# A change to a kernel

A Trainium2 kernel in raw Bass. Each change is traced through the code before it is run; then its result is given, and at the end why.

## The inputs

From the reference program:

~~~python
kernel_name = 'mk_gnn_preln_d1_gnn_r8_7d2c9c'
~~~

The reference program's inputs, by name, type and shape:

~~~text
x: float32 [6250, 128]
src: int32 [100000]
dst: int32 [100000]
edge_type_8: int32 [100000]
node_type_8: int32 [6250]
L0_gnn_Wk: float32 [2, 8, 128, 128]
L0_gnn_Wq: float32 [2, 8, 128, 128]
L0_gnn_Wv: float32 [2, 8, 128, 128]
L0_gnn_Wa: float32 [2, 8, 128, 128]
L0_gnn_pri: float32 [2, 8, 8]
L0_gnn_Watt: float32 [2, 8, 8, 16, 16]
L0_gnn_Wmsg: float32 [2, 8, 8, 16, 16]
L0_gnn_skip: float32 [2, 8]
L0_gnn_ln_g: float32 [2, 128]
L0_gnn_ln_b: float32 [2, 128]
L0_gnn_Wff: float32 [128, 128]
L0_gnn_bff: float32 [128]
~~~

## The kernel

This version passes the check below. Parts that the changes do not touch are left out, as marked.

~~~python
import concourse.bass as bass
from concourse import mybir
from contextlib import ExitStack
F32 = mybir.dt.float32
BF16 = mybir.dt.bfloat16
I32 = mybir.dt.int32
ALU = mybir.AluOpType
ACT = mybir.ActivationFunctionType
AX = mybir.AxisListType
P = 128
N = 6250
E = 100000
D = 128
H = 8
HS = D // H
TN = 8
# ... lines 17 to 22 left out
G = 14
GH = G * H
B = 56
U = 4
T = B * G
# ... lines 28 to 44 left out
def constants(nc, sb, sem, weights):
# ... lines 46 to 52 left out
    c["before"] = sb("before", [P, P])
    c["ones"] = sb("ones", [P, P])
    c["tile_mask"] = sb("tile_mask", [GH, G])
    c["head_of_row"] = sb("head_of_row", [GH, H])
# ... lines 57 to 59 left out
    c["number_i"], c["number"] = sb("number_i", [P, 1], I32), sb("number", [P, 1])
    made, copied = sem("constants_made"), sem("constants_copied")
    with nc.Block() as block:
        @block.sync
        def _(sp):
            sp.wait_ge(cleared, 2 * L)
            with nc.allow_non_contiguous_dma(reason="small weights, once"):
                for l in range(L):
# ... lines 68 to 72 left out
                    for hd in range(H):
                        sp.dma_start(c["pri"][l][hd * HS:(hd + 1) * HS, :],
                                     weights["pri"][l, hd:hd + 1, :].to_broadcast([HS, R])).then_inc(c["relations_in"], 16)
        @block.gpsimd
        def _(pool):
# ... lines 78 to 89 left out
            g.affine_select(out=c["tile_mask"][:, :], in_=one[0:GH, 0:G], compare_op=ALU.is_ge, fill=0.0,
# ... lines 91 to 97 left out
        def _(dve):
# ... lines 99 to 102 left out
            nc.vector.tensor_copy(c["number"][:, :], c["number_i"][:, :]).then_inc(copied, 1)
            nc.vector.tensor_copy(c["row"][:, :], c["type_iota_i"][:, :]).then_inc(copied, 1)
            nc.vector.tensor_copy(c["type_iota"][:, :], c["type_iota_i"][:, 0:TN]).then_inc(copied, 1)
            nc.vector.tensor_reduce(c["head_of_row"][:, :],
                                    c["ident"][0:GH, 0:GH].rearrange("p (g h) -> p h g", h=H),
                                    axis=AX.X, op=ALU.add).then_inc(copied, 1)
    return c
def edge_lists(nc, sem, dst, src, etype, edge_dst, edge_key, unsorted):
# ... lines 111 to 114 left out
    with ExitStack() as st:
        sb = lambda n, s, d=F32: st.enter_context(nc.sbuf_tensor(n, s, d))
# ... lines 117 to 120 left out
        with nc.Block() as block:
# ... lines 122 to 135 left out
            def _(dve):
# ... lines 137 to 143 left out
                v.scalar_tensor_tensor(out=srcs[:, :], in0=srcs[:, :], scalar=float(R), in1=rels[:, :],
                                       op0=ALU.mult, op1=ALU.add).then_inc(keyed, 1)
# ... lines 146 to 156 left out
def edge_sort(nc, c, sem, edge_dst, edge_key, unsorted, slots):
    s = Signals(sem, "sort")
    C1, C2 = 10, 6
    with ExitStack() as st:
        sb = lambda n, sh, d=F32: st.enter_context(nc.sbuf_tensor(f"s_{n}", sh, d))
        dst, key = sb("dst", [P, T], I32), sb("key", [P, T], I32)
        dstf, number = sb("dstf", [P, T]), sb("number", [P, T])
        after, diag, same = sb("after", [P, P]), sb("diag", [P, P]), sb("same", [P, P])
        zero, count, run = sb("zero", [P, NT]), sb("count", [P, NT]), sb("run", [P, NT])
        col, rank, total, held, place = (sb(n, [P, 1]) for n in ("col", "rank", "total", "held", "place"))
# ... lines 167 to 175 left out
        with nc.Block() as block:
# ... lines 177 to 189 left out
            def _(dve):
                v = nc.vector
                def chain(at):
# ... lines 193 to 199 left out
                with where_unsorted(dve):
                    then = chain(0)
# ... lines 202 to 206 left out
                    with dve.Fori(0, T) as t:
                        dve.wait_ge(s["go"], t * 3 + 1)
                        then = chain(t * C1 + 4)
                        then(v.tensor_copy(col[:, :], dstf[:, bass.ds(t, 1)]))
                        then(v.tensor_copy(idx[:, :], dst[:, bass.ds(t, 1)]))
                        then(v.tensor_scalar(diag[:, :], c["ident"][:, :], col[:, 0:1], None, ALU.mult))
                        dve.wait_ge(s["pe"], t + 1)
                        then(v.tensor_scalar(same[:, :], ps[:, :], col[:, 0:1], None, ALU.is_equal))
                        then(v.reduce_sum(total[:, :], same[:, :], axis=AX.X))
                        then(v.tensor_tensor(same[:, :], same[:, :], after[:, :], ALU.mult))
# ... lines 217 to 219 left out
                        then(v.tensor_copy(number[:, bass.ds(t, 1)], rank[:, :]))
                        then(v.tensor_tensor(total[:, :], total[:, :], held[:, :], ALU.add), wait=False)
                    then = chain(4 + T * C1)
# ... lines 223 to 227 left out
                    with dve.Fori(0, T) as t:
                        dve.wait_ge(s["go"], (t + T) * 3 + 2)
                        then = chain(t * C2 + (4 + T * C1 + 3))
                        then(v.tensor_copy(idx[:, :], dst[:, bass.ds(t, 1)]))
                        then(v.tensor_copy(key_c[:, :], key[:, bass.ds(t, 1)]))
                        then(v.tensor_copy(rank[:, :], number[:, bass.ds(t, 1)]))
# ... lines 234 to 245 left out
                    nc.tensor.matmul(ps1[:, :], c["before"][:, :], run[:, NT - 1:NT], start=True, stop=True).then_inc(s["pe"], 1)
            @block.gpsimd
            def _(pool):
# ... lines 249 to 252 left out
                with where_unsorted(pool):
                    pool.wait_ge(s["slots"], 16)
                    ready()
                    with pool.Fori(0, T) as t:
# ... lines 257 to 261 left out
                        g.indirect_dma_start(out=slots[:, :], out_offset=at(idx), in_=total[:, :], in_offset=None).then_inc(s["put"], 16)
# ... lines 263 to 280 left out
def edge_tables(nc, c, sem, x, ntype, edge_dst, edge_key, tab, scratch):
    s = Signals(sem, "tables")
    with ExitStack() as st:
        sb = lambda n, sh, d=F32: st.enter_context(nc.sbuf_tensor(n, sh, d))
# ... lines 285 to 299 left out
        lrb = sb("e_lrb", [GH, B, P])
# ... lines 301 to 304 left out
        ends_, size, tiles_, upto, shift_ = (sb(f"e_{n}", [P, TN]) for n in ("ends", "size", "tiles", "upto", "shift"))
# ... lines 306 to 311 left out
        ps_before, ps_all = (st.enter_context(nc.psum_tensor(f"e_ps_{n}", [P, 512], F32)) for n in ("before", "all"))
# ... lines 313 to 317 left out
        with nc.Block() as block:
            @block.sync
            def _(sp):
# ... lines 321 to 324 left out
                sp.dma_start(scratch["rows"].rearrange("(p t) d -> p t d", t=TT), blank[:, :, :].to_broadcast([P, TT, XW])).then_inc(s["blanked"], 16)
                sp.dma_start(scratch["q"].rearrange("(p t) d -> p t d", t=NT), zero_q[:, :, :].to_broadcast([P, NT, D])).then_inc(s["blanked"], 16)
# ... lines 327 to 347 left out
                for to, of in ((tab["new"], scratch["new"]), (tab["pass"], scratch["pas"])):
                    sp.dma_start(to[:, :], of.rearrange("(p w) -> p w", p=1).to_broadcast([H, T])).then_inc(s["rows_in"], 16)
                rank_d = scratch["rank"].rearrange("(b g o e) -> g o b e", g=G, e=P, o=1)
                for g in range(G):
                    sp.dma_start(lrb[g * H:(g + 1) * H, :, :], rank_d[g].to_broadcast([H, B, P])).then_inc(s["lrb_in"], 16)
# ... lines 353 to 355 left out
            def _(dve):
# ... lines 357 to 378 left out
                then(v.tensor_tensor(r3, c3, c3[:, :, 0:1].to_broadcast([Q, K7, P]), ALU.subtract))
                then(v.tensor_scalar(new_f[:, :], s3[:, :, 0], -BIG, None, ALU.mult))
                v.tensor_copy(rank_b[:, :], rank[:, :]).then_inc(s["rank16"], 1)
                did(v.scalar_tensor_tensor(out=pas_f[:, :], in0=r3[:, :, P - 1], scalar=-BIG, in1=new_f[:, :],
                                           op0=ALU.mult, op1=ALU.add))
# ... lines 384 to 390 left out
                def by_kind():
# ... lines 392 to 396 left out
                    def per_kind(a):
                        return a[:, :].rearrange("p (k o) -> p k o", o=1).to_broadcast([P, TN, NT])
                    flat = lambda a: a[:, :, :].rearrange("p k t -> p (k t)")
                    then(v.tensor_tensor(one_of[:, :, :], nt_i[:, :].rearrange("p (o t) -> p o t", o=1).to_broadcast([P, TN, NT]),
# ... lines 401 to 411 left out
                    then(v.tensor_tensor_scan(upto[:, :], tiles_[:, :], tiles_[:, :], 0.0, ALU.add, ALU.max))
                    then(v.tensor_tensor(shift_[:, :], upto[:, :], tiles_[:, :], ALU.subtract))
                    then(v.scalar_tensor_tensor(out=shift_[:, :], in0=shift_[:, :], scalar=float(P), in1=ends_[:, :], op0=ALU.mult, op1=ALU.subtract))
# ... lines 415 to 418 left out
                    then(v.tensor_tensor(order["at"][:, :, :], order["at"][:, :, :], one_of[:, :, :], ALU.mult))
                    then(v.reduce_sum(place[:, :], order["at"][:, :, :].rearrange("p k t -> p t k"), axis=AX.X))
                    then(v.tensor_scalar(astray[:, :], nt_i[:, :], float(TN), AWAY, ALU.is_equal, ALU.mult))
# ... lines 422 to 425 left out
                    then(v.tensor_tensor(reached[:, :, :], tile_n[:, :].rearrange("p (t o) -> p t o", o=1).to_broadcast([P, TT, TN]),
                                         upto[:, :].rearrange("p (o k) -> p o k", o=1).to_broadcast([P, TT, TN]), ALU.is_ge))
# ... lines 428 to 430 left out
                    then(v.tensor_tensor(tab["type"][:, :, :], kind[:, :].rearrange("p (t o) -> p t o", o=1).to_broadcast([P, TT, TN]),
                                         c["type_iota"][:, :].rearrange("p (o k) -> p o k", o=1).to_broadcast([P, TT, TN]), ALU.is_equal))
                def hots(b, u, i):
                    if i is not None:
                        dve.wait_ge(s["counted"], b - 1)
                    v.tensor_tensor(hot_lo[u][:, :, :], row_b[:, :].rearrange("p (o e) -> p o e", o=1).to_broadcast([P, G, P]),
                                    lo_t[:, bass.ds(b * G, G)].rearrange("p (g o) -> p g o", o=1).to_broadcast([P, G, P]),
# ... lines 438 to 456 left out
                then(v.tensor_tensor(pre[:, :], pre[:, :], has[:, :], ALU.mult))
# ... lines 458 to 464 left out
                did(v.tensor_scalar(tab["seam"][:, :, 1:P], tab["seam"][:, :, 1:P], -BIG, None, ALU.mult))
                dve.wait_ge(s["rows_in"], 48)
                then(v.tensor_scalar(tab["through"][:, :], tab["pass"][:, :], 0.0, None, ALU.is_equal))
                did(v.tensor_scalar(tab["apart"][:, :], tab["through"][:, :], -1.0, 1.0, ALU.mult, ALU.add))
# ... lines 469 to 513 left out
            def _(pool):
# ... lines 515 to 525 left out
                def offsets(b, u, i):
                    if i is not None:
                        pool.wait_ge(s["hot_hi"], b - 1)
                    g.tensor_tensor(off_hi[u][:, :, :], row_b[:, 0:NT].rearrange("p (o e) -> p o e", o=1).to_broadcast([P, G, NT]),
                                    hi_t[:, bass.ds(b * G, G)].rearrange("p (g o) -> p g o", o=1).to_broadcast([P, G, NT]),
# ... lines 531 to 544 left out
def node_stage(nc, c, s, own, spent, l, tab, scratch, acc, weights, out):
# ... lines 546 to 555 left out
        before = l if signals is not ag_in else l - 1
# ... lines 557 to 560 left out
    with ExitStack() as st:
        sb = lambda n, sh, d=F32: st.enter_context(nc.sbuf_tensor(f"n{l}_{n}", sh, d))
# ... lines 563 to 603 left out
        with nc.Block(no_gpsimd_drain=True) as block:
# ... lines 605 to 628 left out
            def _(dve):
                v = nc.vector
                regs = {n: [dve.alloc_register(f"dve_{n}{l}_{k}") for k in range(4)] for n in ("kind", "kind_a")}
                if not first:
# ... lines 633 to 641 left out
                    v.tensor_tensor(by_type[:, :, :], tab["type"][:, :, :],
                                    skip[:, :].rearrange("p (o t) -> p o t", o=1).to_broadcast([P, TT, TN]), ALU.mult).then_inc(s["by_type"], 1)
# ... lines 644 to 648 left out
                if not last:
                    dve.wait_ge(c["relations_in"], 16 * 3 * H * L)
                    v.tensor_scalar(pri[:, :], pri[:, :], float(HS) ** -0.5, None, ALU.mult).then_inc(s["pri"], 1)
                    dve.wait_ge(s["pri"], 1)
                    v.tensor_tensor(bd[0][:, :, :], bd[0][:, :, :],
                                    pri[:, :].rearrange("p (r o) -> p r o", o=1).to_broadcast([P, R, 2 * HS]),
                                    ALU.mult).then_inc(s["built"], 1)
# ... lines 656 to 673 left out
                def residual(i):
                    dve.wait_ge(rows_in[i // TL], 16)
                    v.tensor_tensor(h[:, i, :], h[:, i, :], gain_in[:, :], ALU.mult).then_inc(s["h_gain"], 1)
# ... lines 677 to 686 left out
                def mix(i):
                    u = i % 2
                    dve.wait_ge(s["differ"], i + 1)
                    v.scalar_tensor_tensor(out=h[:, i, :], in0=act_out[u][:, :], scalar=al[:, i:i + 1], in1=h[:, i, :],
                                           op0=ALU.mult, op1=ALU.add).then_inc(s["mix"], 1)
# ... lines 692 to 710 left out
                def inverses(k):
                    four = slice(4 * k, 4 * k + 4)
                    dve.wait_ge(s["root"], k + 1)
                    v.reciprocal(rstd[:, four], var[:, four]).then_inc(s["rstd"], 1)
                    if first:
                        dve.wait_ge(s["rstd"], k + 1)
                        v.scalar_tensor_tensor(out=off[:, four], in0=mean_var[:, four, 0], scalar=-1.0, in1=rstd[:, four],
                                               op0=ALU.mult, op1=ALU.mult).then_inc(s["off"], 1)
                def normalise(i):
# ... lines 720 to 724 left out
                    v.tensor_scalar(norm[i % NQ][:, :], h[:, i, :], mean_var[:, i, 0:1], rstd[:, i:i + 1],
                                    ALU.subtract, ALU.mult).then_inc(s["norm"], 1)
# ... lines 727 to 776 left out
            def _(act):
# ... lines 778 to 780 left out
                if not first:
                    load(skip[:, :], weights["skip"][l - 1:l, :].to_broadcast([P, TN]), s["w_small"])
# ... lines 783 to 786 left out
                if last:
                    load(gain_in[:, :], weights["ln_g"][l - 2:l - 1, :].to_broadcast([P, D]), s["w_small"])
                    load(shift_in[:, :], weights["ln_b"][l - 2:l - 1, :].to_broadcast([P, D]), s["w_small"])
                    load(bff[:, :], weights["bff"].rearrange("(o d) -> o d", o=1).to_broadcast([P, D]), s["w_small"])
# ... lines 791 to 927 left out
                        pe.wait_ge(s["y"], i)
                    t.matmul(ps_out[:, 0:D], ht[i % 2][:, :], wff[:, :], start=True, stop=True).then_inc(s["y_ps"], 1)
                def step(i):
                    if real(i) and not last:
                        relate(i)
                    if real(i + 1):
                        turn_rows(i + 1)
                    if real(i + 7) and not first:
                        linear(i + 7)
                    if real(i + 1):
                        if last:
                            finish(i + 1)
                        else:
                            project(i + 1)
                    if real(i + 8) and not first:
                        turn_sums(i + 8)
                over(step)
            @block.gpsimd
            def _(pool):
                g = nc.gpsimd
                at = lambda ap, i: bass.IndirectOffsetOnAxis(ap=ap[:, i:i + 1], axis=0)
                def gather(i):
                    if i == 0:
                        pool.wait_ge(s["blank"], AG)
                        for u in range(4):
                            pool.wait_ge(a_out[u], 16 * len(range(u, GROUPS, 4)))
                    if i >= AG:
                        pool.wait_ge(s["ag_ps"], i - AG + 1)
                    g.indirect_dma_start(out=ag[i % AG][:, :], out_offset=None, in_=scratch["agg"][:, :], in_offset=at(tab["slot"], i),
                                         bounds_check=NP - 1, oob_is_err=False).then_inc(ag_in[i % AG], 16)
                def put_q(i):
                    if first and i % TL == 0:
                        pool.wait_ge(s["index"], 2 * (i // TL + 1))
                    pool.wait_ge(s["q_sb"], i + 1)
                    g.indirect_dma_start(out=scratch["q"][:, :], out_offset=at(tab["slot"], i), in_=q_sb[i % NQ][:, :], in_offset=None,
                                         bounds_check=NP - 1, oob_is_err=False).then_inc(q_put[i % NQ], 16)
                def put_kv(i):
                    pool.wait_ge(s["kv_a"], 2 * i + 2)
                    pool.wait_ge(s["kv_v"], 2 * i + 2)
                    g.indirect_dma_start(out=scratch["kv"].rearrange("(n r) d -> n (r d)", r=R), out_offset=at(tab["id"], i),
                                         in_=kv[i % KV][:, :, :, :].rearrange("p r a d -> p (r a d)"), in_offset=None,
                                         bounds_check=N - 1, oob_is_err=False).then_inc(kv_put[i % KV], 16)
                def put_out(i):
                    pool.wait_ge(s["y"], i + 1)
                    g.indirect_dma_start(out=out[:, :], out_offset=at(tab["id"], i), in_=y[i % NQ][:, :], in_offset=None,
                                         bounds_check=N - 1, oob_is_err=False).then_inc(q_put[i % NQ], 16)
                if not first:
                    for i in range(AG - 1):
                        gather(i)
                def step(i):
                    if real(i + 7 + AG) and not first:
                        gather(i + 7 + AG)
                    if real(i + 1) and not last:
                        put_q(i + 1)
                    if real(i):
                        if last:
                            put_out(i)
                        else:
                            put_kv(i)
                over(step)
                for u in range(NQ):
                    pool.wait_ge(q_put[u], count(q_put, u, len(range(u, TT, NQ))))
                if not last:
                    for u in range(KV):
                        pool.wait_ge(kv_put[u], count(kv_put, u, len(range(u, TT, KV))))
def edge_stage(nc, c, s, rows_in, spent, l, tab, scratch, acc):
    q_in = [s[f"q_in{u}"] for u in range(2)]
    ranks_in = [s[f"ranks_in{u}"] for u in range(2)]
    EARLY = 8
    FOUR = 4
    NF = -(-G // FOUR)
    AHEAD = 2 * U
    fours = [range(FOUR * k, min(G, FOUR * (k + 1))) for k in range(NF)]
    with ExitStack() as st:
        sb = lambda n, sh, d=F32: st.enter_context(nc.sbuf_tensor(f"g{l}_{n}", sh, d))
        pb = lambda n, sh: st.enter_context(nc.psum_tensor(f"g{l}_{n}", sh, F32))
        ids = [sb(f"ids{u}", [P, U * G], I32) for u in range(2)]
        rows = [sb(f"rows{j}", [P, G, 2 * D]) for j in range(U)]
        qw = [sb(f"qw{u}", [P, G, D]) for u in range(2)]
        rank_row = [sb(f"rank_row{u}", [P, G * P], BF16) for u in range(2)]
# ... lines 1008 to 1014 stand in the diff
        below, grown, part, share = (sb(n, [H, 2, G]) for n in ("below", "grown", "part", "share"))
        whole = sb("whole", [H, G])
        seam = sb("seam", [GH, P + 1], BF16)
        same = sb("same", [GH, P + 1], BF16)
        scale = [sb(f"scale{u}", [P, 2, G]) for u in range(2)]
        gained = [sb(f"gained{u}", [P, 1]) for u in range(2)]
        ps_q = [pb(f"ps_q{u}", [P, FOUR, D]) for u in range(2)]
        ps_hot = [pb(f"ps_hot{u}", [P, FOUR, P]) for u in range(2)]
# ... lines 1023 to 1028 stand in the diff
            for j in range(U):
                body(0, j, j)
            with engine.Fori(1, count // U) as i:
                for j in range(U):
                    body(i, j, i * U + j)
            if after:
                after()
        def in_flight(i, j, b):
            whole_ = isinstance(b, int)
            return tuple(None if whole_ and not 0 <= b - n < B else (b - n, (j - n) % U) for n in range(3))
        def early(b, n):
            return isinstance(b, int) and b < n
        def windows(engine, regs, b, g):
            if g % 4 == 0:
                engine.reg_load(regs, tab["w0"][0:1, bass.ds(b * NB + g, 4)])
            return engine.snap(regs[g % 4], min_val=0, max_val=N)
        with nc.Block(no_gpsimd_drain=True) as block:
            @block.sync
            def _(sp):
                spent.clear(sp)
                regs = [sp.alloc_register(f"sp_window{l}_{k}") for k in range(4)]
                rank_d = scratch["rank16"].rearrange("(b o w) -> b o w", o=1, w=G * P)
                def ranks(b, u):
                    sp.dma_start(rank_row[u][:, :], rank_d[bass.ds(b, 1), :, :].rearrange("b o w -> (b o) w").to_broadcast([P, G * P])).then_inc(ranks_in[u], 16)
                def batch(i, j, b):
                    u = j % 2
                    if not early(b, 2):
                        sp.wait_ge(s["spread"], (b - 1) * NF)
                    for g in range(G):
                        w = windows(sp, regs, b, g)
                        sp.dma_start(qw[u][:, g, :], scratch["q"][bass.ds(w, P), :]).then_inc(q_in[u], 16)
                    if not early(b, 1):
                        sp.wait_ge(s["hot_t"], b)
                    ranks(b + 1, 1 - u)
                ranks(0, 0)
                over(sp, batch, None)
                sp.wait_ge(ranks_in[0], (B // 2 + 1) * 16)
            @block.gpsimd
            def _(pool):
                g_ = nc.gpsimd
                def number(first, u):
                    g_.tensor_copy(ids[u][:, :], tab["key"][:, bass.ds(first * G, U * G)]).then_inc(s["ids"], 1)
                def batch(b, j, half, turn):
                    for g in range(G):
                        if g % FOUR == 0 and not early(b, U):
                            pool.wait_ge(s["sums"], (b - U) * NF + g // FOUR + 1)
                            pool.sem_inc(s["go"], 1)
                        if g == EARLY and j == U - 1:
                            number(b + 1, 1 - half)
                        if g == 0 and j == 0:
                            pool.wait_ge(s["ids"], turn + 1)
                            pool.sem_inc(s["go"], 1)
                        g_.indirect_dma_start(out=rows[j][:, g, :], out_offset=None, in_=scratch["kv"][:, :],
                                              in_offset=bass.IndirectOffsetOnAxis(ap=ids[half][:, j * G + g:j * G + g + 1], axis=0)).then_inc(rows_in[2 * j + (g >= EARLY)], 16)
                def eight(first, turn):
                    for n in range(AHEAD):
                        batch(first + n, n % U, n // U, turn + n // U)
                number(0, 0)
                eight(0, 0)
                with pool.Fori(1, B // AHEAD) as i:
                    eight(i * AHEAD, i * 2)
                pool.wait_ge(s["ids"], B // U + 1)
            @block.vector
            def _(dve):
                v = nc.vector
                def one_hot(b, u, turn):
                    dve.wait_ge(ranks_in[u], turn * 16)
# ... lines 1096 to 1102 stand in the diff
                    if k == 0:
                        dve.wait_ge(rows_in[2 * j], (i + 1) * 16 * EARLY)
                    if k * FOUR == EARLY:
                        dve.wait_ge(rows_in[2 * j + 1], (i + 1) * 16 * (G - EARLY))
                    half = rows[j][:, four[0]:four[-1] + 1, 0:D]
                    dve.wait_ge(s["spread"], b * NF + k + 1)
                    v.tensor_tensor(half, half, ps_q[k % 2][:, 0:len(four), :], ALU.mult).then_inc(s["prod"], 1)
                def scores(j, b):
                    dve.wait_ge(s["prod"], b * NF + NF)
                    v.reduce_sum(score[:, :, :], rows[j][:, :, 0:D].rearrange("p g (h d) -> p g h d", h=H),
                                 axis=AX.X).then_inc(s["score"], 1)
                def of_tiles(a):
                    return c["tile_mask"][:, :].rearrange("p (o g) -> p o g", o=1).to_broadcast([GH, 2, G]), \
                        a[:, 0:P:P - 1].rearrange("p (a o) -> p a o", o=1).to_broadcast([GH, 2, G])
                def own_maxima(b):
                    dve.wait_ge(s["score_t"], b + 1)
                    dve.wait_ge(s["flags"], 2 * b + 2)
                    v.tensor_tensor_scan(fwd[:, :], seam[:, 0:P], score_t, -BIG, ALU.add, ALU.max).then_inc(s["chain"], 1)
                    dve.wait_ge(s["chain"], b * CHAIN + 1)
                    v.tensor_tensor_scan(top[:, ::-1], seam[:, 1:P + 1][:, ::-1], fwd[:, ::-1], -BIG, ALU.add, ALU.max).then_inc(s["chain"], 1)
                    dve.wait_ge(s["chain"], b * CHAIN + 2)
                    v.tensor_tensor(shifted[:, :], score_t, top[:, :], ALU.subtract).then_inc(s["shifted"], 1)
                    mask, two = of_tiles(top)
                    v.tensor_tensor(ends[:, 0:2, :], mask, two, ALU.mult).then_inc(s["ends"], 1)
                def own_shares(b):
                    dve.wait_ge(s["exp_t"], b + 1)
                    v.tensor_tensor_scan(upto[:, :], same[:, 0:P], exp_t[:, :], 0.0, ALU.mult, ALU.add).then_inc(s["chain"], 1)
                    dve.wait_ge(s["chain"], b * CHAIN + 3)
                    v.tensor_tensor_scan(total[:, ::-1], seam[:, 1:P + 1][:, ::-1], upto[:, ::-1], -BIG, ALU.add, ALU.max).then_inc(s["chain"], 1)
# ... lines 1132 to 1140 stand in the diff
                                         tops[:, bass.ds(b * G, 1)], ALU.add, ALU.max).then_inc(s["chain"], 1)
                    dve.wait_ge(s["chain"], b * CHAIN + 6)
                    v.tensor_tensor(before[:, :], tops[:, bass.ds(b * G, G)], tab["new"][:, bass.ds(b * G, G)], ALU.add).then_inc(s["chain"], 1)
                    dve.wait_ge(s["chain"], b * CHAIN + 7)
                    v.tensor_tensor(joint[:, :], before[:, :], first_top, ALU.max).then_inc(s["chain"], 1)
                    dve.wait_ge(s["chain"], b * CHAIN + 8)
                    v.tensor_tensor(below[:, 1, :], first_top, joint[:, :], ALU.subtract).then_inc(s["below"], 1)
                    v.tensor_tensor(below[:, 0, :], before[:, :], joint[:, :], ALU.subtract).then_inc(s["below"], 1)
                def joined_sums(b):
                    dve.wait_ge(s["grown"], b + 1)
                    v.tensor_tensor(coeff[:, :], grown[:, 0, :], tab["through"][:, bass.ds(b * G, G)], ALU.mult).then_inc(s["chain"], 1)
                    v.tensor_tensor(add[:, :], grown[:, 1, :], tab["apart"][:, bass.ds(b * G, G)], ALU.max).then_inc(s["chain"], 1)
                    v.tensor_tensor(part[:, 1, :], grown[:, 1, :], first_sum, ALU.mult).then_inc(s["chain"], 1)
                    dve.wait_ge(s["chain"], b * CHAIN + 10)
                    v.tensor_tensor(add[:, :], add[:, :], last_sum, ALU.mult).then_inc(s["chain"], 1)
                    dve.wait_ge(s["chain"], b * CHAIN + 12)
                    v.tensor_tensor_scan(sums_of[:, bass.ds(b * G + 1, G)], coeff[:, :], add[:, :], sums_of[:, bass.ds(b * G, 1)],
                                         ALU.mult, ALU.add).then_inc(s["chain"], 1)
                    dve.wait_ge(s["chain"], b * CHAIN + 13)
                    v.tensor_tensor(part[:, 0, :], grown[:, 0, :], sums_of[:, bass.ds(b * G, G)], ALU.mult).then_inc(s["chain"], 1)
                    dve.wait_ge(s["chain"], b * CHAIN + 14)
                    v.tensor_tensor(whole[:, :], part[:, 0, :], part[:, 1, :], ALU.add).then_inc(s["chain"], 1)
                    dve.wait_ge(s["chain"], b * CHAIN + 15)
                    v.reciprocal(whole[:, :], whole[:, :]).then_inc(s["chain"], 1)
                    dve.wait_ge(s["chain"], b * CHAIN + 16)
                    v.tensor_tensor(share[:, :, :], part[:, :, :], whole[:, :].rearrange("p (o g) -> p o g", o=1).to_broadcast([H, 2, G]),
                                    ALU.mult).then_inc(s["share"], 1)
                def messages(b, j):
                    dve.wait_ge(s["alpha_ps"], b + 1)
                    half = rows[j][:, :, D:2 * D].rearrange("p g (h d) -> p g h d", h=H)
                    v.tensor_tensor(half, half, alpha_ps.rearrange("p (g h o) -> p g h o", h=H, o=1).to_broadcast([P, G, H, HS]),
                                    ALU.mult).then_inc(s["message"], 1)
                def step(i, j, b):
                    new, mid, old = in_flight(i, j, b)
                    if new:
                        products(i, j, b, 0)
                    if mid:
                        own_maxima(mid[0])
                    if new:
                        products(i, j, b, 1)
                    if new and in_flight(i, j + 1, b + 1)[0]:
                        one_hot(b + 1, (j + 1) % 2, i * 2 + (j + 1) // 2 + 1)
                    if mid:
                        own_shares(mid[0])
                    if new:
                        products(i, j, b, 2)
                    if mid:
                        joined_tops(mid[0])
                    if new:
                        products(i, j, b, 3)
                    if mid:
                        messages(*mid)
                        joined_sums(mid[0])
                    if new:
                        scores(j, b)
# ... lines 1196 to 1203 stand in the diff
                over(dve, step, end, B - U)
            @block.scalar
            def _(act):
                a = nc.scalar
                regs = [act.alloc_register(f"act_window{l}_{k}") for k in range(4)]
                def means(b, j, k, tiles):
                    for g in tiles:
                        w = windows(act, regs, b, g)
# ... lines 1212 to 1218 stand in the diff
                                     scale=scale[j % 2][:, 1, g:g + 1]).then_inc(s["gained"], 1)
                        if not (early(b, 1) and g == 0):
                            act.wait_ge(s["copied"], b * G + g)
                        a.activation(acc[:, bass.ds(w + 1, P - 1)], ps_sum[k % 2][:, g % FOUR, 1:P], ACT.Copy).then_inc(s["copied"], 1)
                        act.wait_ge(s["gained"], b * G + g + 1)
                        if not (early(b, 1) and g == 0):
                            act.wait_ge(s["joined"], b * G + g)
                        at = acc[:, bass.ds(w, 1)]
                        a.activation(at, at, ACT.Identity, scale=scale[j % 2][:, 0, g:g + 1], bias=gained[g % 2][:, :]).then_inc(s["joined"], 1)
                def turned(b, j, k):
                    four = fours[k]
                    act.wait_ge(s["turned_ps"], b * NF + k + 1)
                    a.activation(hot[j][:, four[0]:four[-1] + 1, :], ps_hot[k % 2][:, 0:len(four), :], ACT.Copy).then_inc(s["turned"], 1)
                def flags(b):
                    if not early(b, 1):
                        act.wait_ge(s["alpha"], b)
                    of_batch = tab["seam"][:, bass.ds(b, 1), :].rearrange("p o e -> p (o e)")
                    a.activation(seam[:, :], of_batch, ACT.Copy).then_inc(s["flags"], 1)
                    a.activation(same[:, :], of_batch, ACT.Relu, bias=c["ones"][0:GH, 0:1]).then_inc(s["flags"], 1)
                def step(i, j, b):
                    new, mid, old = in_flight(i, j, b)
                    if mid:
                        act.wait_ge(s["shifted"], mid[0] + 1)
                        a.activation(exp_t[:, :], shifted[:, :], ACT.Exp).then_inc(s["exp_t"], 1)
                    if old:
                        means(*old, 0, fours[0])
                    if new:
                        turned(b, j, 0)
                    if old:
                        means(*old, 1, fours[1])
                    if mid:
                        act.wait_ge(s["below"], 2 * mid[0] + 2)
                        a.activation(grown[:, :, :], below[:, :, :], ACT.Exp).then_inc(s["grown"], 1)
                    if new:
                        turned(b, j, 1)
                    if old:
                        means(*old, 2, fours[2])
                    if new:
                        turned(b, j, 2)
                    if mid:
                        act.wait_ge(s["scale_ps"], mid[0] + 1)
                        a.activation(scale[mid[1] % 2][:, :, :], scale_ps.rearrange("p (a g) -> p a g", a=2), ACT.Copy).then_inc(s["scale_sb"], 1)
                    if old:
                        means(*old, 3, fours[3])
                    if new:
                        turned(b, j, 3)
                        flags(b)
                def end():
                    for n in range(2):
                        step(B // U, n, B + n)
                over(act, step, end)
                act.wait_ge(s["joined"], T)
            @block.tensor
            def _(pe):
                t = nc.tensor
                def sums(b, j, k):
                    if k == 0:
                        pe.wait_ge(s["message"], b + 1)
                        pe.wait_ge(s["turned"], (b + 1) * NF)
                    if not (early(b, 1) and k < 2):
                        pe.wait_ge(s["joined"], b * G + fours[k - 2][-1] + 1 if k >= 2 else (b - 1) * G + fours[k + 2][-1] + 1)
                    for g in fours[k]:
                        ins = t.matmul(ps_sum[k % 2][:, g % FOUR, :], rows[j][:, g, D:2 * D], hot[j][:, g, :], start=True, stop=True)
                    ins.then_inc(s["sums"], 1)
                def turn(b, j, k):
                    if not (early(b, 1) and k < 2):
                        pe.wait_ge(s["turned"], b * NF + k - 1)
                    for n, g in enumerate(fours[k]):
                        ins = t.transpose(ps_hot[k % 2][:, n, :], hot_t[j % 2][:, g, :], c["ident"][:, :])
                    ins.then_inc(s["turned_ps"], 1)
                def spread(i, j, b, k):
                    if k == 0:
                        pe.wait_ge(q_in[j % 2], (i * 2 + j // 2 + 1) * 16 * G)
                        pe.wait_ge(s["hot_t"], b + 1)
                    if not (early(b, 1) and k < 2):
                        pe.wait_ge(s["prod"], b * NF + k - 1)
                    for n, g in enumerate(fours[k]):
                        ins = t.matmul(ps_q[k % 2][:, n, :], hot_t[j % 2][:, g, :], qw[j % 2][:, g, :], start=True, stop=True)
                    ins.then_inc(s["spread"], 1)
                def step(i, j, b):
                    new, mid, old = in_flight(i, j, b)
                    if new:
                        spread(i, j, b, 0)
                        spread(i, j, b, 1)
                    if mid:
                        pe.wait_ge(s["score"], mid[0] + 1)
                        t.transpose(score_t, score[:, :, :].rearrange("p g h -> p (g h)"), c["ident"][:, :]).then_inc(s["score_t"], 1)
                    if old:
                        sums(*old, 0)
                    if new:
                        turn(b, j, 0)
                        spread(i, j, b, 2)
                    if old:
                        sums(*old, 1)
                    if new:
# ... lines 1314 to 1321 stand in the diff
                    if old:
                        sums(*old, 2)
                    if new:
                        turn(b, j, 2)
                    if old:
                        sums(*old, 3)
                    if new:
                        turn(b, j, 3)
                    if mid:
                        pe.wait_ge(s["share"], mid[0] + 1)
                        t.matmul(scale_ps, c["head_of_feature"][:, :], share[:, :, :].rearrange("p a g -> p (a g)"), start=True, stop=True).then_inc(s["scale_ps"], 1)
                def end():
                    for n in range(2):
                        step(B // U, n, B + n)
                over(pe, step, end)
CHAIN = 16
def gnn(nc: bass.Bass, x, src, dst, edge_type_8, node_type_8, Wk, Wq, Wv, Wa, pri, Watt, Wmsg, skip, ln_g, ln_b,
        Wff, bff, out):
    weights = dict(Wk=Wk, Wq=Wq, Wv=Wv, Wa=Wa, pri=pri, Watt=Watt, Wmsg=Wmsg, skip=skip, ln_g=ln_g, ln_b=ln_b,
                   Wff=Wff, bff=bff)
    dram = lambda n, sh, d=F32: nc.dram_tensor(n, sh, d, kind="Internal").ap()
    edge_dst, edge_key = dram("edge_dst", [EP + 1], I32), dram("edge_key", [EP], I32)
    scratch = dict(w0=dram("window_starts", [B * NB], I32), rank=dram("edge_rank", [EP]), agg=dram("node_agg", [NP, D]), rank16=dram("edge_rank16", [EP + G * P], BF16), new=dram("tile_new", [T], BF16),
                   pas=dram("tile_pass", [T], BF16), rows=dram("node_rows", [TT * P, XW]), h=dram("node_h", [TT * P, D]),
                   q=dram("node_q", [NP, D]), kv=dram("node_kv", [N * R, 2 * D]))
    with ExitStack() as st:
        sb = lambda n, s, d=F32: st.enter_context(nc.sbuf_tensor(n, s, d))
        sem = lambda n: st.enter_context(nc.semaphore(n))
        c = constants(nc, sb, sem, weights)
        tab = dict(key=sb("edge_key_sb", [P, T + U * G], I32), tile_type=sb("tile_type", [1, TT], I32),
                   seam=sb("seam_flags", [GH, B, P + 1], BF16),
                   w0=sb("window_starts_sb", [1, B * NB], I32), new=sb("tile_new_sb", [H, T], BF16),
                   id=sb("node_id", [P, TT], I32), slot=sb("node_slot", [P, TT], I32), type=sb("node_type", [P, TT, TN]))
        tab["pass"], tab["through"], tab["apart"] = (sb(f"tile_{n}_sb", [H, T], BF16) for n in ("pass", "through", "apart"))
        unsorted = sb("unsorted", [1, 1], I32)
        edge_lists(nc, sem, dst, src, edge_type_8, edge_dst, edge_key, unsorted)
        edge_sort(nc, c, sem, edge_dst, edge_key, unsorted, dram("dst_slots", [NP, 1]))
        edge_tables(nc, c, sem, x, node_type_8, edge_dst, edge_key, tab, scratch)
        acc = sb("acc", [P, NP])
        own = lambda name, count: [sem(f"{name}{k}") for k in range(count)]
        put = dict(kv_put=own("nodes_kv_put", 3), q_put=own("nodes_q_put", 3), ag_in=own("nodes_ag_in", 4))
        nodes, edges = Signals(sem, "nodes"), Signals(sem, "edges")
        for l in range(L):
            node_stage(nc, c, nodes, put, edges, l, tab, scratch, acc, weights, out)
            edge_stage(nc, c, edges, own(f"edges{l}_rows_in", 2 * U), nodes, l, tab, scratch, acc)
        node_stage(nc, c, nodes, put, edges, L, tab, scratch, acc, weights, out)
_INS = ["x", "src", "dst", "edge_type_8", "node_type_8"] + ["L0_gnn_" + n for n in (
    "Wk", "Wq", "Wv", "Wa", "pri", "Watt", "Wmsg", "skip", "ln_g", "ln_b", "Wff", "bff")]
def kernel(**inputs):
    import numpy as _np
    import concourse.bacc as _bacc
    from concourse.bass_utils import run_bass_kernel_spmd as _run
    nc = _bacc.Bacc("TRN2", target_bir_lowering=False, num_devices=1)
    arrays, args = {}, []
    for name in _INS:
        a = _np.ascontiguousarray(inputs[name])
        arrays[f"in_{name}"] = a
        args.append(nc.dram_tensor(f"in_{name}", a.shape, mybir.dt.from_np(a.dtype), kind="ExternalInput").ap())
    out = nc.dram_tensor("out_nodes", (N, D), F32, kind="ExternalOutput").ap()
    gnn(nc, *args, out)
    r = _run(nc, [arrays], core_ids=[0])
    return r.results[0]["out_nodes"]
~~~

## The check

Each version is built for the chip and then run in the instruction-level simulator with its race detector on. The run must end, and the outputs must be finite and agree with the reference within bounds. A version can fail by a data race, a semaphore race, a deadlock, NaN or inf, wrong values, a read of memory that it has not written, or a refusal by the build. The simulator fills memory that was never written with NaN and refuses most reads of bytes that still belong to an earlier tile.

## Change 1, to the kernel above

~~~diff
--- before.py
+++ after.py
@@ -1008,7 +1008,7 @@
         hot_t = [sb(f"hot_t{u}", [P, G, P]) for u in range(2)]
         hot = [sb(f"hot{j}", [P, G, P]) for j in range(U)]
         score = sb("score", [P, G, H])
-        fwd, top, shifted, exp_t, upto, total, alpha = (sb(n, [GH, P]) for n in ("fwd", "top", "shifted", "exp_t", "upto", "total", "alpha"))
+        top, shifted, exp_t, total, alpha = (sb(n, [GH, P]) for n in ("top", "shifted", "exp_t", "total", "alpha"))
         ends = sb("ends", [GH, 4, G])
         tops, sums_of = sb("tops", [H, T + 1]), sb("sums_of", [H, T + 1])
         before, joint, coeff, add = (sb(n, [H, G]) for n in ("before", "joint", "coeff", "add"))
@@ -1023,6 +1023,8 @@
         ps_sum = [pb(f"ps_sum{u}", [P, FOUR, P]) for u in range(2)]
         ps_a, ps_b = pb("ps_a", [P, 512]), pb("ps_b", [P, 512])
         score_t, ends_ps = ps_a[0:GH, 0:P], ps_a[0:H, P:P + 4 * G]
+        fwd, upto, number_ps = ps_a[0:GH, 2 * P:3 * P], ps_a[0:GH, 3 * P:4 * P], ps_a[:, 2 * P - 1:2 * P]
+        inverse = fwd
         alpha_ps, scale_ps = ps_b[:, 0:GH], ps_b[:, P:P + 2 * G]
         first_top, last_top, first_sum, last_sum = (ends_ps[:, n * G:(n + 1) * G] for n in range(4))
         def over(engine, body, after, count=B):
@@ -1096,7 +1098,7 @@
                     if not early(b, 2):
                         dve.wait_ge(s["spread"], (b - 1) * NF)
                         dve.wait_ge(s["turned_ps"], (b - 1) * NF)
-                    v.tensor_scalar(hot_t[u][:, :, :].rearrange("p g e -> p (g e)"), rank_row[u][:, :], c["number"][:, 0:1], None,
+                    v.tensor_tensor(hot_t[u][:, :, :].rearrange("p g e -> p (g e)"), rank_row[u][:, :], number_ps.to_broadcast([P, G * P]),
                                     ALU.is_equal).then_inc(s["hot_t"], 1)
                 def products(i, j, b, k):
                     four = fours[k]
@@ -1132,9 +1134,9 @@
                     dve.wait_ge(s["chain"], b * CHAIN + 4)
                     mask, two = of_tiles(total)
                     v.tensor_tensor(ends[:, 2:4, :], mask, two, ALU.mult).then_inc(s["ends"], 1)
-                    v.reciprocal(upto[:, :], total[:, :]).then_inc(s["chain"], 1)
+                    v.reciprocal(inverse[:, :], total[:, :]).then_inc(s["chain"], 1)
                     dve.wait_ge(s["chain"], b * CHAIN + 5)
-                    v.tensor_tensor(alpha[:, :], exp_t[:, :], upto[:, :], ALU.mult).then_inc(s["alpha"], 1)
+                    v.tensor_tensor(alpha[:, :], exp_t[:, :], inverse[:, :], ALU.mult).then_inc(s["alpha"], 1)
                 def joined_tops(b):
                     dve.wait_ge(s["ends_ps"], b + 1)
                     v.tensor_tensor_scan(tops[:, bass.ds(b * G + 1, G)], tab["pass"][:, bass.ds(b * G, G)], last_top,
@@ -1196,8 +1198,9 @@
                 v.memset(acc[:, :], 0.0).then_inc(s["zeroed"], 1)
                 v.memset(tops[:, 0:1], -BIG).then_inc(s["zeroed"], 1)
                 v.memset(sums_of[:, 0:1], 0.0).then_inc(s["zeroed"], 1)
+                v.tensor_copy(number_ps, c["number"][:, :]).then_inc(s["zeroed"], 1)
+                dve.wait_ge(s["zeroed"], 4)
                 one_hot(0, 0, 1)
-                dve.wait_ge(s["zeroed"], 3)
                 def end():
                     for n in range(U + 1):
                         step(B // U - 1, n, B - U + n)
@@ -1212,7 +1215,7 @@
                         if g % FOUR == 0:
                             act.wait_ge(s["sums"], b * NF + k + 1)
                         if early(b, 1) and g == 0:
-                            act.wait_ge(s["zeroed"], 3)
+                            act.wait_ge(s["zeroed"], 4)
                         if not (early(b, 1) and g < 2):
                             act.wait_ge(s["joined"], b * G + g - 1)
                         a.activation(gained[g % 2][:, :], ps_sum[k % 2][:, g % FOUR, 0:1], ACT.Copy,
@@ -1314,8 +1317,8 @@
                         turn(b, j, 1)
                     if mid:
                         pe.wait_ge(s["ends"], 2 * mid[0] + 2)
+                        pe.wait_ge(s["alpha"], mid[0] + 1)
                         t.matmul(ends_ps, c["head_of_row"][:, :], ends[:, :, :].rearrange("p a g -> p (a g)"), start=True, stop=True).then_inc(s["ends_ps"], 1)
-                        pe.wait_ge(s["alpha"], mid[0] + 1)
                         t.transpose(alpha_ps, alpha[:, :], c["ident"][0:GH, 0:GH]).then_inc(s["alpha_ps"], 1)
                     if new:
                         spread(i, j, b, 3)
~~~

### Trace

1. The hunks in order.
- Hunk 1: SBUF tensors `fwd` and `upto` are dropped.
- Hunk 2: `fwd` = `ps_a[0:112, 256:384]`, `upto` = `ps_a[0:112, 384:512]`, `number_ps` = `ps_a[:, 255:256]`; `inverse` is a second name for `fwd`.
- Hunk 3: `one_hot` becomes a `tensor_tensor` of `rank_row[u]` with `number_ps` broadcast to [128, 1792].
- Hunk 4: the reciprocal writes `inverse`, and `alpha` reads it.
- Hunk 5: a copy fills `number_ps`; VectorE waits for `zeroed` 4 ahead of `one_hot(0, 0, 1)`.
- Hunk 6: ScalarE waits for `zeroed` 4.
- Hunk 7: TensorE's wait on `alpha` moves above the `ends_ps` matmul.

2. Layout. `ps_a` is 512 fp32 columns, 2048 bytes, one bank. `score_t` holds columns 0 to 127, `ends_ps` 128 to 183 (4 × 14 = 56) on partitions 0 to 7, `number_ps` 255, `fwd` 256 to 383, `upto` 384 to 511. No ranges overlap and the last ends at the bank's edge. No PSUM tensor is added and SBUF shrinks.

3. Operand legality. The Trainium skill, "PSUM — Partial Sum Buffer", allows VectorE one tensor input from PSUM and 4-byte writes; it also warns that two engines on one bank and quadrant collide even on disjoint columns, and that a `first_mm` matmul clears written-bits, not data. PSUM inputs per instruction:
- scan into `fwd`: `score_t` only, fp32 output in the same bank, one engine;
- scan into `top`: `fwd` only;
- `shifted`: `score_t` only, since `top` stays in SBUF;
- scan into `upto`: none, fp32 output;
- scan into `total`: `upto` only;
- reciprocal: none, fp32 output;
- `alpha`: `inverse` only;
- `one_hot`: `number_ps` only, at byte 1020, a multiple of 4.
Each has at most one. Both TensorE writers of `ps_a` overwrite their own columns, so column 255 keeps its data.

4. First writers. `number_ps` is written on all 128 partitions by `tensor_copy(number_ps, c["number"][:, :])`; `wait_ge(s["zeroed"], 4)` needs all three memsets and the copy, so `one_hot(0, 0, 1)` reads written bytes. ScalarE's 4 is the same total. Each `edge_stage` call repeats the copy into its own `ps_a`. The clearing of `zeroed` between layers is in lines left out. `fwd`, `upto` and `inverse` are each written before their readers, behind `chain` waits 1, 3 and 5.

5. The alias `inverse = fwd`. For batch m, `fwd` is read by the scan that makes `chain` 16m+2, and the reciprocal sits behind `chain >= 16m+4`. The next write of `fwd` (batch m+1) waits `flags >= 2(m+1)+2`, and `flags(m+1)` waits `alpha >= m+1`, the completion of the multiply that reads `inverse`. Counts: m=0 needs `flags` 4, which follows `alpha` 1; m=54 needs 112, which follows `alpha` 55. The next write of `upto` follows `chain >= 16(m+1)+2`, passed only after the `total` scan of batch m. The `chain` increments per batch are unchanged at 16: 2 + 3 + 3 + 8.

6. TensorE writes `ps_a` twice a step: the `score_t` transpose and the `ends_ps` matmul. Does VectorE touch the bank during the transpose for batch m? It waits `score >= m+1`. `scores(j, b)` is the last VectorE instruction of step m. In that step the reads of `ends_ps` for batch m-1 finished behind `chain` waits up to 16(m-1)+16, except `below`, which `grown` covers; `one_hot(m+1)` lies earlier in the step. In step m+1 VectorE runs `products(.., 0)` on `ps_q`, then waits `score_t >= m+1` before any `ps_a` access. `one_hot(m+2)` comes after that wait. For m=0, `one_hot(1)` is issued in step 0, before `scores`.

7. Is `one_hot(m+1)` complete when `score` reaches m+1? No wait on `hot_t` lies between them in that step: TensorE's `hot_t >= m+2` stands in `spread(i, j, b, 0)` of step m+1, which is issued before the transpose. With b = m+1 the line is `pe.wait_ge(s["hot_t"], b + 1)`, so `hot_t >= m+2`, the completion of `one_hot(m+1)`. For m=0: `hot_t` 2; m=30: 32; m=54: 56, the last one. For m=55 there is no new batch and no further `one_hot`. That wait closes the suspicion.

8. The `ends_ps` matmul for batch m, in step m+1. VectorE's order in that step: `own_maxima(m)`, `products 1`, `one_hot(m+2)`, `own_shares(m)`, `products 2`, `joined_tops(m)`. With the old wait, `ends >= 2m+2` alone, the matmul could run beside the reciprocal writing `inverse`. Now `pe.wait_ge(s["alpha"], mid[0] + 1)` precedes it; `alpha` follows `chain >= 16m+5`, which covers both scans and the reciprocal. `shifted`'s read of `score_t` is covered through `exp_t >= m+1`. After `alpha`, the next `ps_a` access is in `joined_tops`, behind `ends_ps >= m+1`.

9. That leaves `one_hot(m+2)` reading column 255, quadrant 0 included, against this matmul. TensorE's last `hot_t` wait was m+2, and `one_hot(m+2)` makes m+3. For m=0 it has waited for 2 and the copy of batch 2 makes 3. No semaphore of its own covers it. The order rests on the engine: the PSUM page states that VectorE's queue is strict FIFO, and the Trainium skill, "VectorE: DVE Perf Modes", states that the next operation does not start until the pipe has emptied, while warning that this is no fence for written data. The access here is a read, four waited instructions ahead of `alpha`, so its reads are consumed before `alpha` completes. The bytes are also disjoint from `ends_ps`: column 255 against 128 to 183. The order holds, though less explicitly than in step 7.

10. Deadlock from hunk 7? `alpha` for batch m needs `products 1` (`spread >= 4(m+1)+2`, issued at the head of TensorE's step), `one_hot(m+2)` (`spread` and `turned_ps >= 4(m+1)`, from the previous step; `ranks_in` after `hot_t >= m+1`), and `exp_t`, ScalarE's first instruction of the step. None waits on `ends_ps`; `joined_tops` does, but it follows `alpha`. No cycle forms, for m=0, 30 or 55.

11. ScalarE touches `ps_hot`, `ps_sum` and `ps_b`, never `ps_a`. Values: `is_equal` compares the same bf16 ranks with the same fp32 partition number, and all moved intermediates stay fp32, so results are unchanged.

12. Weighing. No certain fault was found. The riskiest new accesses are VectorE's writes and reads of `inverse` in the bank the `ends_ps` matmul writes, closed by the moved `pe.wait_ge(s["alpha"], mid[0] + 1)`. Next is `one_hot`'s read of `number_ps` against that matmul, ordered by VectorE's queue ahead of `alpha`; a bank conflict reported there is the most likely way to fail, a build refusal of a PSUM scan output or broadcast operand the second. The forecast is a pass.

Verdict before the run: it passes the check (chance of passing: 77 in 100).

### Result

The version passed the check. It also gave the right result on a Trainium2 chip.

## Why change 1 passed

A near version failed with a data race:

~~~text
PsumBankConflict: PSUM bank conflict (core 0): PE WRITE(g0_ps_a) and the earlier DVE WRITE(g0_ps_a) both use PSUM bank 6, partitions 0-31, and nothing orders them: the earlier instruction is DVE instruction #496 and engine PE is only synchronized with DVE instructions through #495.
Prior Instruction I-6843 : DVE Reciprocal out=[dt.float32@g0_ps_a_set+256:[[512, 112], [1, 128]]] in=[dt.float32@g0_total_set:[[128, 112], [1, 128]]]  update:S[edges_chain]++1
[cut]
~~~

From that version to this one:

~~~diff
--- before.py
+++ after.py
@@ -1318,6 +1318,6 @@
                     if mid:
                         pe.wait_ge(s["ends"], 2 * mid[0] + 2)
+                        pe.wait_ge(s["alpha"], mid[0] + 1)
                         t.matmul(ends_ps, c["head_of_row"][:, :], ends[:, :, :].rearrange("p a g -> p (a g)"), start=True, stop=True).then_inc(s["ends_ps"], 1)
-                        pe.wait_ge(s["alpha"], mid[0] + 1)
                         t.transpose(alpha_ps, alpha[:, :], c["ident"][0:GH, 0:GH]).then_inc(s["alpha_ps"], 1)
                     if new:
~~~

The change moves `fwd`, `upto`, `inverse` and `number_ps` into `ps_a`, one 2 KiB bank that TensorE also writes, through the `score_t` transpose and the `ends_ps` matmul. The deciding rule is in the Trainium skill, "PSUM — Partial Sum Buffer": two engines on one bank and 32-partition quadrant collide even on disjoint columns.

The weakest place is the `ends_ps` matmul. In `own_shares`, the instruction that raises `ends` to 2m+2 comes directly before `v.reciprocal(inverse[:, :], total[:, :])`. With only `pe.wait_ge(s["ends"], 2 * mid[0] + 2)` ahead of it, the matmul (partitions 0 to 7, columns 128 to 183) may overlap the reciprocal's write of columns 256 to 383. The near version's message names this: the Reciprocal I-6843 at `g0_ps_a_set+256` is DVE instruction #496, and PE is synchronized only through #495, which fits the `ends` multiply. The printed part of the message does not name the PE write; of TensorE's two writes to `ps_a`, the `ends_ps` matmul is the one that waits on `ends`, and it is the only instruction that the diff puts behind the `alpha` wait.

Moving `pe.wait_ge(s["alpha"], mid[0] + 1)` above the matmul closes it. `alpha` is raised by the multiply behind `chain >= b * CHAIN + 5`, after the reciprocal completes, and that multiply is VectorE's last access to the bank until `joined_tops` waits on `ends_ps`. Before the change the reciprocal wrote SBUF, so the later wait sufficed.

The trace in hindsight. Step 8 decided it: it named the reciprocal's write against the `ends_ps` matmul and the moved `alpha` wait. Step 9 says "the copy of batch 2 makes 3"; that instruction is the `is_equal` compare in `one_hot`, and the count 3 is right. Step 9 also overstates the page it cites for the pipe flush: that page adds that a next operation which is not held starts earlier. The result settles step 9's doubt for the checker, whose message counts synchronization by DVE instruction number, so a wait on `alpha` covers the earlier `one_hot`. It also settles step 12's build doubt: PSUM scan outputs and the broadcast `number_ps` operand were accepted, and the chip run gave the right result. Step 4 rested on left-out lines for the clearing of `zeroed`, and said so.

To carry over. When a raw Bass change moves VectorE scratch into spare columns of a PSUM bank that TensorE also writes, check that each TensorE write waits on the completion of VectorE's last access to that bank and quadrant, not only on the producer of its own input.
